# A change to a kernel

A Trainium2 kernel in raw Bass. Each change is traced through the code before it is run; then its result is given, and at the end why.

## The inputs

From the reference program:

~~~python
kernel_name = 'mk_sandwich_d1_jaxref_r8_dd99a0'
~~~

The reference program's inputs, by name, type and shape:

~~~text
L0_attn_hidden_states: float32 [16, 512, 128]
L0_attn_Wq: float32 [128, 1024]
L0_attn_Wk: float32 [128, 256]
L0_attn_Wv: float32 [128, 256]
L0_attn_Wo: float32 [1024, 128]
L0_attn_Wg1: float32 [128, 16]
L0_attn_Wg2: float32 [16, 256]
L0_attn_bg2: float32 [256]
L0_attn_g_norm_weight: float32 [64]
L0_ffn_router_w: float32 [8, 128]
L0_ffn_router_b: float32 [8]
L0_ffn_gate_w: float32 [8, 512, 128]
L0_ffn_up_w: float32 [8, 512, 128]
L0_ffn_down_w: float32 [8, 128, 512]
~~~

## The kernel

This version passes the check below. Parts that the changes do not touch are left out, as marked.

~~~python
from contextlib import ExitStack
import numpy as np
import concourse.bass as bass
from concourse import mybir
P = 128
F32 = mybir.dt.float32
U32 = mybir.dt.uint32
I32 = mybir.dt.int32
BF16 = mybir.dt.bfloat16
ALU = mybir.AluOpType
ACT = mybir.ActivationFunctionType
LOG_EXP = "natural_log_exp_and_others"
SILU = "silu_and_others"
AX = mybir.AxisListType.X
D = 64
C = 64
HID = 128
LOW = 16
PAIRS = 2
R = 4
E = 8
FF = 512
FB = FF // P
ROWS = 256
XW = HID + 2
NORM_EPS = 1e-6
LN_EPS = 1e-5
GATE_NORMALIZER = 16.0
C_IDENT, C_MASK, C_TRI, C_IOTA = 0, 128, 192, 320
C_EPS_HEAD, C_EPS_LN, C_BASE = 328, 329, 330
C_ONES = C_BASE + 8
C_GOAL = C_ONES + 8
C_PAD = C_GOAL + 8
# ... lines 34 to 40 stand in the diff
C_RW = C_GN + 1
C_RB = C_RW + E
C_HALF = C_RB + E
C_LEAST = C_HALF + 2
C_END = C_LEAST + E
def build(nc, x, wq, wk, wv, wo, wg, wgate, wup, wdown, consts, out):
    S, L, _ = x.shape
    NC = L // C
    NT = L // P
    T = S * L
    CAP = T + ROWS
    TILES = 2 * T // ROWS + E - 1 + LAST_LEAST
    TC = T // P // TJ
    ctx = ExitStack()
    with ctx:
        def sb(name, shape, dt=F32):
            return ctx.enter_context(nc.sbuf_tensor(name, shape, dt))
        def ps(name, shape):
            return ctx.enter_context(nc.psum_tensor(name, shape, F32))
        def sem(name):
            return ctx.enter_context(nc.semaphore(name))
        xs_dram = nc.dram_tensor("expert_rows", (E * CAP + ROWS, XW), F32).ap()
        ys_dram = nc.dram_tensor("expert_out", (2 * T + ROWS, HID), F32).ap()
        x1_dram = nc.dram_tensor("after_attention", (T, HID), F32).ap()
        cst = sb("cst", [P, C_END])
        wq_sb = sb("wq_sb", [P, PAIRS, R, P])
        wk_sb = sb("wk_sb", [P, PAIRS, P])
        wv_sb = sb("wv_sb", [P, 2 * PAIRS * D])
        wo_sb = sb("wo_sb", [P, PAIRS * R, HID])
# ... lines 70 to 74 left out
        wdown_sb = sb("wdown_sb", [P, E, FB, HID])
# ... lines 76 to 89 left out
        xa = sb("xa", [P, NT, HID])
        xr = sb("xr", [P, NT, HID])
        xn = sb("xn", [P, NT, HID])
        xnT = sb("xnT", [P, L])
        arena = sb("arena", [P, TC, TJ, HID])
        flat = arena[:].rearrange("p n j h -> p (n j h)")
# ... lines 96 to 119 left out
        an = sb("an", [P, NT, HID])
        x1 = sb("x1", [P, NT, HID])
# ... lines 122 to 128 left out
        both = sb("both", [P, NT, E], BF16)
        place = sb("place", [P, NT, E])
        base = sb("base", [P, E])
        placed = sb("placed", [P, 2, NT, E])
        rowf = sb("rowf", [P, 2, NT])
        rowi = sb("rowi", [P, 2, NT], U32)
        last_rowi = sb("last_rowi", [P, 2, NT], U32)
        diff = sb("diff", [P, NT])
        ediff = sb("ediff", [P, NT])
        den = sb("den", [P, NT])
        gts = sb("gts", [P, 2, NT])
        goal = sb("goal", [P, 2, NT])
        later = sb("later", [P, 2, NT])
        cnt = sb("cnt", [P, E])
        cnt_i = sb("cnt_i", [P, E], I32)
        til_i = sb("til_i", [P, E], I32)
        til = sb("til", [P, E])
        cum = sb("cum", [P, E])
        cum_i = sb("cum_i", [P, E], U32)
        end_i = sb("end_i", [P, E], U32)
        xt = sb("xt", [P, 2, XW])
        tail_next = sb("tail_next", [P, 2, 2])
        tail = sb("tail", [P, 2, 2])
        xtT = sb("xtT", [P, ROWS])
        y = sb("y", [P, 2, HID])
        sil = kJ[:].rearrange("p n j -> p (n j)").rearrange("p (f n) -> p f n", f=FB)
        hT = vJ[:].rearrange("p n a j -> p (n a j)")[:, 0:FB * ROWS].rearrange("p (f n) -> p f n", f=FB)
        tst = sb("tst", [P, 2, TJ, 6])
# ... lines 157 to 164 stand in the diff
        ya = pieces(qT[:].rearrange("p a n r c -> p (a n r c)"), kT[:].rearrange("p n a j -> p (n a j)"),
                    aT[:].rearrange("p n a j -> p (n a j)"), S_mid[:].rearrange("p n a j -> p (n a j)"))
        yb = pieces(wgate_sb[:].rearrange("p e f -> p (e f)"), wup_sb[:].rearrange("p e f -> p (e f)"))
        pS = ps("pA", [P, 2, PAIRS * R * C])
        pA = [pS[:, n, :].rearrange("p (a c) -> p a c", a=PAIRS) for n in range(2)]
        pR = ps("pO", [P, 2, 4 * P])
        pO = [pR[:, n, :].rearrange("p (k v) -> p k v", v=P) for n in range(2)]
        pJ = [ps(f"pJ{n}", [P, 512]) for n in range(2)]
        pT = ps("pT", [P, 512])
# ... lines 174 to 179 stand in the diff
        key_bank = [pO[0][:].rearrange("p k v -> p (k v)"), pO[1][:].rearrange("p k v -> p (k v)")]
        UPTO = [4, NC - 1]
        merge_bank = [pW[:, 0:HID], pJ[0][:, 0:HID], pW[:, 0:HID], pW[:, 0:HID]]
        def gate_bank(j, p):
            return pO[p][:].rearrange("p k v -> p (k v)") if at_start(j) else pJ[0][:]
        def state_turn(n):
            c = n // 2 - 1 if n % 2 == 0 and n >= 2 else None
            return c
        block = ctx.enter_context(nc.Block())
        tail_ready = sem("tail_ready")
        goal_ready = sem("goal_ready")
        copied = sem("copied")
        last_copied = sem("last_copied")
        tail_next_ready = sem("tail_next_ready")
        tail_kept = sem("tail_kept")
        y_free = sem("y_free")
# ... lines 196 to 206 stand in the diff
        kv_in = sem("kv_in")
        q_in = sem("q_in")
        rest_in = sem("rest_in")
        nbg2_made = sem("nbg2_made")
        scan_made = sem("scan_made")
        blank_made = sem("blank_made")
        own_ready = sem("own_ready")
        zeros_made = sem("zeros_made")
        const_made = sem("const_made")
        xa_in = sem("xa_in")
        xr_in = sem("xr_in")
        x1_out = sem("x1_out")
        xn_stat = sem("xn_stat")
        xn_rstd = sem("xn_rstd")
        xn_lnv = sem("xn_lnv")
        xn_ready = sem("xn_ready")
        xnT_psum = sem("xnT_psum")
        xnT_ready = sem("xnT_ready")
        w12_psum = sem("w12_psum")
        w12_ready = sem("w12_ready")
        z_psum = sem("z_psum")
        absz_ready = sem("absz_ready")
        relz_ready = sem("relz_ready")
        ez_ready = sem("ez_ready")
        lz_ready = sem("lz_ready")
        gate_ready = sem("gate_ready")
        run_ready = sem("run_ready")
# ... lines 234 to 295 left out
        tail_in = sem("tail_in")
# ... lines 297 to 308 left out
        c_lnv = sem("c_lnv")
        c_rstd = sem("c_rstd")
        c_norm = sem("c_norm")
        c_res = sem("c_res")
# ... lines 313 to 318 left out
        def settle(eng):
            eng.sem_inc(settled, 1)
# ... lines 321 to 324 left out
        def wide(ap, *shape):
            return ap.to_broadcast(list(shape))
# ... lines 327 to 329 left out
        BIG = [(wgate_sb, wgate), (wup_sb, wup), (wdown_sb, wdown)]
        ysum = ys_dram[0:2 * T].rearrange("(k p n m) h -> k n p (m h)", k=2, p=P, m=TJ)
        @block.sync
        def _(sp):
# ... lines 334 to 342 left out
            for dst, src in BIG:
                sp.dma_start(dst[:], src).then_inc(tail_in, 16)
            def sequence(i, ahead, last=False):
# ... lines 346 to 352 left out
                if last:
# ... lines 354 to 356 left out
                    for e in range(E):
                        first = sp.value_load(end_i[0:1, e:e + 1], min_val=e * CAP, max_val=e * CAP + T - L)
                        sp.dma_start(xs_dram[bass.ds(first, PAD_ROWS * P)].rearrange("(p a) h -> p a h", p=P),
# ... lines 360 to 375 left out
            def load_rows(first):
                sp.dma_start(xt[:], xs_dram[bass.ds(first, ROWS)].rearrange("(t p) h -> p t h", p=P))\
                  .then_inc(xt_in, 16)
            def load_tile(e, t):
                sp.wait_ge(xt_psum, FIRST + t)
                settle(sp)
                sp.wait_ge(tail_next_ready, FIRST + t)
                settle(sp)
                if e == 0:
                    load_rows(t * ROWS)
                else:
                    load_rows(nc.s_assert_within(
                        (t - ends[e - 1]) * ROWS + e * CAP, min_val=e * CAP, max_val=(e + 1) * CAP - ROWS,
                        skip_runtime_bounds_check_because="tile t of expert e lies in its own rows"))
            for e in range(E):
                with sp.Fori(0 if e == 0 else ends[e - 1], ends[e]) as t:
                    load_tile(e, t)
            total = ends[E - 1]
            sp.wait_ge(xt_psum, FIRST + total)
            settle(sp)
            sp.wait_ge(tail_next_ready, FIRST + total)
            settle(sp)
            load_rows(E * CAP)
            sp.wait_ge(xt_in, total * 16 + 16)
            settle(sp)
            ob = out.rearrange("s l h -> (s l) h").rearrange("(p n m) h -> n p (m h)", p=P, m=TJ)
            sp.wait_ge(y_out, total * 32)
            settle(sp)
# ... lines 404 to 413 stand in the diff
        def _(pe):
            mm, tr = nc.tensor.matmul, nc.tensor.transpose
            def norm_transposes(j, routed=False):
                pe.wait_ge(xn_ready, j * NT + NT)
                if routed:
                    pe.wait_ge(an_ready, (j - 1) * NT)
                for t in range(NT):
                    last = tr(pW[:, t * P:(t + 1) * P], xn[:, t, :], ident)
                last.then_inc(xnT_psum, 1)
            def gate_weights():
                mm(pT[:, 0:PAIRS * P], wg_sb[:, 0:P], wg_sb[:, P:P + PAIRS * P], start=True, stop=True)\
                    .then_inc(w12_psum, 1)
            def gate_logits(j, p):
                if p == 0:
                    pe.wait_ge(xnT_ready, j + 1)
                elif not at_start(j):
                    pe.wait_ge(relz_ready, j * 2 + 1)
                mm(gate_bank(j, p), w12_sb[:, p, :], xnT[:], start=True, stop=True).then_inc(z_psum, 1)
            def project_keys(j, routed=False):
                if not at_start(j):
                    pe.wait_ge(relz_ready, j * 2 + 2)
                if not at_start(j):
                    pe.wait_ge(an_ready, j * NT - 2)
                for p in range(PAIRS):
                    if p == 1 and routed:
                        pe.wait_ge(base_ready, FIRST + j - 1)
# ... lines 440 to 465 left out
            def state_updates(j):
# ... lines 467 to 469 left out
                for c in range(NC - 1):
                    for p in range(PAIRS):
                        for h in range(2):
                            rows = slice(p * C, p * C + C)
# ... lines 474 to 476 left out
            def scores(i, c):
# ... lines 478 to 482 left out
                for n in (c, c + 1):
                    for p in range(PAIRS):
                        for h in range(2):
                            rows = slice(h * D, h * D + D)
# ... lines 487 to 552 left out
            def router_transposes(i, n, rows, tiles=WHOLE):
                pe.wait_ge(x1n_ready, FIRST + i * NT + tiles[-1] + 1)
                for t in tiles:
                    last = tr(pJ[1][:, t * P:(t + 1) * P], rows[:, 0, t, 0:HID], ident)
# ... lines 557 to 603 left out
                key_transposes(i + 1)
                merge_heads(i, NT - 1, True)
                state_updates(i + 1)
                project_queries(i + 1)
            turn(0, False)
            with pe.Fori(1, S - 1) as i:
                turn(i, True)
            chunks(S - 1, False, True)
            pe.wait_ge(base_ready, FIRST + S - 1)
            router_transposes(S - 1, S - 1, last_rows, HALVES[0])
            out_transposes(S - 1, NC - 1)
            logits(S - 1, HALVES[0])
            merge_heads(S - 1, NT - 1, False)
            ranks(S - 1, HALVES[0])
            pe.wait_ge(base_ready, FIRST + S)
            router_transposes(S - 1, S, last_rows, HALVES[1])
            logits(S, HALVES[1])
            ranks(S, HALVES[1])
            def rows_transposed(t):
                pe.wait_ge(xt_in, t * 16 + 16)
                for k in range(2):
                    last = tr(pT[:, k * P:(k + 1) * P], xt[:, k, 0:HID], ident)
                last.then_inc(xt_psum, 1)
            pe.wait_ge(tail_in, 16 * len(BIG))
            pe.wait_ge(counts_ready, 1)
            bank = [pA[0][:].rearrange("p a c -> p (a c)"), pA[1][:].rearrange("p a c -> p (a c)"),
                    pJ[0][:], pJ[1][:]]
# ... lines 631 to 636 stand in the diff
                    for f in range(FB):
                        pe.wait_ge(h_ready, FIRST + t * FB)
                        mm(bank[f][:, 0:ROWS], wgate_sb[:, e, f * P:(f + 1) * P], xtT[:], start=True, stop=True)
                        mm(bank[f][:, ROWS:2 * ROWS], wup_sb[:, e, f * P:(f + 1) * P], xtT[:],
                           start=True, stop=True).then_inc(up_psum, 1)
                    rows_transposed(t + 1)
                    pe.wait_ge(y_ready, FIRST + t * 2)
                    for f in range(FB):
                        pe.wait_ge(h_ready, FIRST + t * FB + f + 1)
                        for k in range(2):
                            last = mm(ybank[k], hT[:, f, k * P:(k + 1) * P], wdown_sb[:, e, f, :],
                                      start=(f == 0), stop=(f == FB - 1))
                    last.then_inc(y_psum, 1)
            halves = [slice(0, W // 2), slice(W // 2, W)]
            def lower_experts(n):
                pe.wait_ge(a_in[n], 16)
                if n == 0:
                    pe.wait_ge(h_ready, FIRST + ends[E - 1] * FB)
                elif n == 2:
                    pe.wait_ge(xt_ready, ends[E - 1] + 1)
# ... lines 657 to 664 stand in the diff
                pe.wait_ge(b_in[n], 16)
                for half in range(2):
                    mm(eight[n % DEEP * 2 + half], ident, yb[n][:, halves[half]], start=False, stop=True)\
                        .then_inc(c_sum, 1)
            for n in range(DEEP):
                lower_experts(n)
            for n in range(DEEP):
                upper_experts(n)
            for n in range(DEEP, TC):
                lower_experts(n)
                upper_experts(n)
        @block.scalar
        def _(act):
            a = nc.scalar.activation
            def eps(col):
                return cst[:, col:col + 1]
            def norm_rstd(j):
                act.wait_ge(xn_stat, j * 2 * NT + 2 * NT)
                a(lnv[:, 0, :], mv[:, 0, :, 1], ACT.Ln, bias=eps(C_EPS_LN)).then_inc(xn_lnv, 1)
                act.wait_ge(xn_lnv, j + 1)
                a(rstd[:, 0, :], lnv[:, 0, :], ACT.Exp, scale=-0.5).then_inc(xn_rstd, 1)
            def norm_T(j):
                act.wait_ge(xnT_psum, j + 1)
                a(xnT[:], pW[:], ACT.Copy).then_inc(xnT_ready, 1)
            def gates(j, p):
                gate_abs(j, p)
                gate_relu(j, p)
            def gate_abs(j, p):
# ... lines 693 to 695 left out
                a(absz[:, p, :], gate_bank(j, p), ACT.Abs, bias=bg2_sb[:, p:p + 1]).then_inc(absz_ready, 1)
            def gate_relu(j, p):
                a(relz[:, p, :], gate_bank(j, p), ACT.Relu, scale=-1.0, bias=nbg2_sb[:, p:p + 1])\
# ... lines 699 to 702 left out
            def gate_exp(j, p):
                act.wait_ge(absz_ready, j * 2 + p + 1)
                a(absz[:, p, :], absz[:, p, :], ACT.Exp, scale=-1.0).then_inc(ez_ready, 1)
            def gate_log(j, p):
                act.wait_ge(ez_ready, j * 2 + p + 1)
                a(absz[:, p, :], absz[:, p, :], ACT.Ln, bias=1.0).then_inc(lz_ready, 1)
# ... lines 709 to 711 left out
            def key_decays(j, p):
                act.wait_ge(rel_ready, j * 2 + p + 1)
                a(shrink[:, p, :], rel[:, p, :], ACT.Exp, scale=1.0 / GATE_NORMALIZER).then_inc(decay_ready, 1)
            def query_decays(j, p):
                a(grow[:, p, :], rel[:, p, :], ACT.Exp, scale=-1.0 / GATE_NORMALIZER).then_inc(decay_ready, 1)
            def steps_of(j):
                act.wait_ge(steplog_ready, j + 1)
                a(step[:, :, 0:NC - 1], step_log[:, :, 0:NC - 1], ACT.Exp,
                  scale=-1.0 / GATE_NORMALIZER).then_inc(step_ready, 1)
            def values(j, groups=range(NT // 2)):
                for g in groups:
                    act.wait_ge(v_psum, j * 2 + g + 1)
                    tiles = vJ[:, 4 * g:4 * g + 4, :, :].rearrange("p (t o) q d -> p t o q d", o=2)
                    for odd in range(2):
                        came = slice(odd * C, odd * C + C)
                        for p in range(PAIRS):
                            goes = slice(p * C, p * C + C)
                            a(tiles[goes, :, odd, :, p * D:p * D + D],
                              pA[g][came, :, :].rearrange("p t (q h d) -> p t q h d", h=2, d=D)[:, :, p, :, :],
                              ACT.Copy).then_inc(v_ready, 1)
# ... lines 732 to 735 left out
            def head_scale(i, c):
                act.wait_ge(ss_ready, i * NC + c + 1)
                a(lnss[:, c % 2, :], ss[:, c % 2, :], ACT.Ln, scale=1.0 / D, bias=eps(C_EPS_HEAD))\
                    .then_inc(lnss_ready, 1)
                act.wait_ge(lnss_ready, i * NC + c + 1)
                a(rs[:, c % 2, :], lnss[:, c % 2, :], ACT.Exp, scale=-0.5).then_inc(rs_ready, 1)
            def out_T(i, c):
                act.wait_ge(ot_psum, i * NC + c + 1)
                a(oT[:, (c // 2) % 2, :, c % 2, :], pT[:].rearrange("p (b c) -> p b c", c=C), ACT.Copy,
                  scale=gn_sb[:, 0:1]).then_inc(ot_ready, 1)
            def merged_rstd(i, t):
                act.wait_ge(w_stat, (i * NT + t) * 2 + 2)
                a(lnv[:, 1, t:t + 1], mv[:, 1, t, 1:2], ACT.Ln, bias=eps(C_EPS_LN)).then_inc(w_lnv, 1)
                act.wait_ge(w_lnv, i * NT + t + 1)
                a(rstd[:, 1, t:t + 1], lnv[:, 1, t:t + 1], ACT.Exp, scale=-0.5).then_inc(w_rstd, 1)
# ... lines 751 to 787 left out
            def router_rstd(i, n, tiles=WHOLE):
                part = slice(tiles[0], tiles[-1] + 1)
                act.wait_ge(r_aggr, i * NT + tiles[-1] + 1)
                a(lnv[:, 2, part], mv[:, 2, part, 1], ACT.Ln, bias=eps(C_EPS_LN)).then_inc(r_lnv, 1)
                act.wait_ge(r_lnv, n + 1)
                a(rstd[:, 2, part], lnv[:, 2, part], ACT.Exp, scale=-0.5).then_inc(r_rstd, 1)
            def router_T(n, tiles=WHOLE):
                act.wait_ge(x1nT_psum, n + 1)
                a(x1nT[:, tiles[0]:tiles[-1] + 1, :].rearrange("p t j -> p (t j)"),
                  pJ[1][:, tiles[0] * P:(tiles[-1] + 1) * P], ACT.Copy).then_inc(x1nT_ready, 1)
            def router_exp(n, tiles=WHOLE):
                part = slice(tiles[0], tiles[-1] + 1)
                act.wait_ge(diff_ready, n + 1)
                a(ediff[:, part], diff[:, part], ACT.Exp).then_inc(ediff_ready, 1)
            def copy_last_rows(tiles):
                part = slice(tiles[0], tiles[-1] + 1)
                act.wait_ge(x1n_ready, FIRST + (S - 1) * NT + tiles[-1] + 1)
                a(last_rows[:, 1, part, 0:HID], last_rows[:, 0, part, 0:HID], ACT.Copy).then_inc(last_copied, 1)
# ... lines 806 to 848 left out
            a(xtT[:], pT[:, 0:ROWS], ACT.Copy).then_inc(xt_ready, 1)
            def tile(t, fetch=None):
                for f in range(FB):
                    act.wait_ge(up_psum, t * FB + f + 1)
                    act.wait_ge(h_ready, FIRST + t * FB)
                    a(sil[:, f, :], bank[f][:, 0:ROWS], ACT.Silu).then_inc(silu_ready, 1)
                act.wait_ge(xt_psum, FIRST + t + 2)
                a(xtT[:], pT[:, 0:ROWS], ACT.Copy).then_inc(xt_ready, 1)
                if fetch is not None:
                    fetch()
                act.wait_ge(y_psum, FIRST + t + 1)
                act.wait_ge(y_free, FIRST + t)
                act.wait_ge(tail_kept, FIRST + t + 1)
                for k in range(2):
                    a(y[:, k, :], pO[k][:, 0, :], ACT.Copy, scale=tail[:, k, 0:1]).then_inc(y_ready, 1)
            x1b = x1_dram.rearrange("(p n j) h -> n p j h", p=P, j=TJ)
            act.wait_ge(x1_out, FIRST + 16 * S)
            def after_attention(n):
                act.dma_start(arena[:, n, :, :], x1b[n]).then_inc(x1_back, 16)
            def lower_rows(u):
                for n in range(u * NT, u * NT + NT):
                    act.dma_start(ya[n], ysum[0, n]).then_inc(a_in[n], 16)
            for n in range(TC):
                tile(n, lambda n=n: after_attention(n))
            lower = act.value_load(cum_i[0:1, E - 2:E - 1], min_val=T // ROWS, max_val=TILES - LAST_LEAST)
            with act.Fori(TC, lower) as t:
                tile(t)
            tile(lower)
            for u in range(1, LAST_LEAST):
                tile(lower + u, lambda u=u: lower_rows(u - 1))
            with act.Fori(lower + LAST_LEAST, total) as t:
                tile(t)
            act.preload_act_table_set(LOG_EXP)
            def row_rstd(n):
                act.wait_ge(c_stat, (n + 1) * 2 * TJ)
# ... lines 884 to 900 stand in the diff
            def norm_stats(j):
                dve.wait_ge(xa_in, j * 16 + 16)
                if not at_start(j):
                    dve.wait_ge(xn_ready, j * NT)
                for t in range(NT):
                    v.bn_stats(st[:, 0, t, :], xa[:, t, :]).then_inc(xn_stat, 1)
                dve.wait_ge(xn_stat, j * 2 * NT + NT)
                settle(dve)
                for t in range(NT):
                    v.bn_aggr(mv[:, 0, t, :], st[:, 0, t, :]).then_inc(xn_stat, 1)
            def gate_scan(j, p):
                dve.wait_ge(gate_ready, j * 2 + p + 1)
                v.tensor_tensor_scan(run[:, p, :], in_chunk[:], relz[:, p, :], 0.0, ALU.mult, ALU.add)\
                    .then_inc(run_ready, 1)
            def gate_steps(j):
                dve.wait_ge(rel_ready, j * 2 + 2)
                mid = C // 2 - 1
                rn = run[:].rearrange("p a (n c) -> p a n c", c=C)
                ln = rel[:].rearrange("p a (n c) -> p a n c", c=C)
                v.tensor_tensor(step_log[:, :, 0:NC - 1], ln[:, :, 0:NC - 1, C - 1], rn[:, :, 1:NC, mid], ALU.add)\
                    .then_inc(steplog_ready, 1)
            def keys(j):
                for p in range(PAIRS):
                    dve.wait_ge(decay_ready, j * 4 + 2 * p + 1)
                    dve.wait_ge(k_psum, j * 2 + p + 1)
                    v.scalar_tensor_tensor(
                        out=kT[:, :, p, :], in0=pJ[p][:].rearrange("p (n c) -> p n c", c=C), scalar=0.0,
                        in1=shrink[:, p, :].rearrange("p (n c) -> p n c", c=C),
                        op0=ALU.max, op1=ALU.mult).then_inc(k_ready, 1)
# ... lines 930 to 935 left out
            def query(j, b):
                dve.wait_ge(decay_ready, j * 4 + 4)
                dve.wait_ge(q_psum, j * 8 + b + 1)
                v.scalar_tensor_tensor(
                    out=qT[:, b // R, :, b % R, :], in0=four[b % 4].rearrange("p (n c) -> p n c", c=C),
                    scalar=0.0, in1=grow[:, b // R, :].rearrange("p (n c) -> p n c", c=C),
                    op0=ALU.max, op1=ALU.mult).then_inc(q_ready, 1)
            def state(j, c):
# ... lines 944 to 948 left out
                else:
                    dve.wait_ge(raw_ready, j * (NC - 1) + c)
                    for p in range(PAIRS):
                        ins = v.scalar_tensor_tensor(
                            out=S_raw[:, c, p, :], in0=S_raw[:, c - 1, p, :],
                            scalar=step[:, p, c - 1:c], in1=came[:, p, :], op0=ALU.mult, op1=ALU.add)
# ... lines 955 to 969 left out
            def mask(i, c):
                dve.wait_ge(a_psum, i * (NC // 2) + c // 2 + 1)
                half = slice(c % 2 * R * C, (c % 2 + 1) * R * C)
                v.tensor_tensor(
                    aT[:, c % 2, :, :].rearrange("p h (r c) -> p h r c", c=C),
                    pS[:, :, half].rearrange("p h (r c) -> p h r c", c=C),
                    wide(causal.unsqueeze(1).unsqueeze(1), P, 2, R, C), ALU.mult).then_inc(a_ready, 1)
            def head_norm(i, c, last=False):
                dve.wait_ge(sq_ready, i * NC + c + 1)
                v.tensor_reduce(ss[:, c % 2, :], sq[:, c % 2, :].rearrange("p (n d) -> p n d", d=D), AX, ALU.add)\
# ... lines 980 to 985 left out
                v.tensor_tensor(
                    on[:, c % 2, :, :].rearrange("p k (h d) -> p (k h) d", d=D),
                    pO[c % 2][:].rearrange("p k (h d) -> p (k h) d", d=D),
                    wide(rs[:, c % 2, :].unsqueeze(2), P, 8, D), ALU.mult).then_inc(on_ready, 1)
# ... lines 990 to 999 left out
            def merged_apply(i, t):
                dve.wait_ge(w_rstd, i * NT + t + 1)
                dve.wait_ge(x1_ready, FIRST + i * NT)
                v.tensor_scalar(an[:, t, :], merge_bank[t], mv[:, 1, t, 0:1], rstd[:, 1, t:t + 1],
                                ALU.subtract, ALU.mult).then_inc(an_ready, 1)
# ... lines 1005 to 1048 left out
            def last_residual(t):
# ... lines 1050 to 1054 left out
                v.tensor_tensor(x1[:, t, :], an[:, t, :], xr[:, t, :], ALU.add).then_inc(x1_ready, 1)
            def last_norm(n, tiles):
                dve.wait_ge(r_rstd, n + 1)
                for t in tiles:
                    v.tensor_scalar(last_rows[:, 0, t, 0:HID], x1[:, t, :], mv[:, 2, t, 0:1], rstd[:, 2, t:t + 1],
                                    ALU.subtract, ALU.mult).then_inc(x1n_ready, 1)
            def choose(i, n, tiles=WHOLE):
                part = slice(tiles[0], tiles[-1] + 1)
                m = len(tiles)
                dve.wait_ge(logit_psum, n + 1)
                v.tensor_tensor(logit[:, part, :],
                                pJ[1][:, tiles[0] * E:(tiles[-1] + 1) * E].rearrange("p (t e) -> p t e", e=E),
                                wide(rb_sb.unsqueeze(1), P, m, E), ALU.add).then_inc(logit_ready, 1)
# ... lines 1068 to 1075 left out
                v.tensor_tensor(diff[:, part], top[:, part, 1], top[:, part, 0], ALU.subtract).then_inc(diff_ready, 1)
# ... lines 1077 to 1079 left out
                for k in range(2):
                    v.tensor_tensor(pick[:, k, part, :], wide(iota8.unsqueeze(1), P, m, E),
                                    wide(top_f[:, part, k:k + 1], P, m, E), ALU.is_equal).then_inc(pick_ready, 1)
                dve.wait_ge(pick_ready, n * 2 + 2)
                v.tensor_tensor(both[:, part, :], pick[:, 0, part, :], pick[:, 1, part, :], ALU.add)\
# ... lines 1085 to 1088 left out
            def weigh(n, rows, tiles=WHOLE):
                part = slice(tiles[0], tiles[-1] + 1)
                dve.wait_ge(ediff_ready, n + 1)
                v.tensor_scalar(den[:, part], ediff[:, part], 1.0, None, ALU.add).then_inc(den_ready, 1)
# ... lines 1093 to 1095 left out
                v.tensor_tensor(gts[:, 1, part], gts[:, 0, part], ediff[:, part], ALU.mult).then_inc(g2_ready, 1)
                dve.wait_ge(later_ready, n * 2 + 2)
                v.scalar_tensor_tensor(out=rows.bitcast(U32)[:, :, part, HID + 1], in0=later[:, :, part],
                                       scalar=float(T), in1=goal[:, :, part], op0=ALU.mult, op1=ALU.add)\
                    .then_inc(tail_ready, 1)
                dve.wait_ge(g2_ready, n + 1)
                v.tensor_copy(rows[:, :, part, HID], gts[:, :, part]).then_inc(tail_ready, 1)
            def next_goals(n):
                dve.wait_ge(tail_ready, n * 2 + 2)
                v.tensor_scalar(goal[:], goal[:], float(L), None, ALU.add).then_inc(goal_ready, 1)
            def places(n, rows_at, tiles=WHOLE):
                part = slice(tiles[0], tiles[-1] + 1)
# ... lines 1108 to 1110 left out
                v.tensor_tensor(place[:, part, :],
                                pJ[1][:, tiles[0] * E:(tiles[-1] + 1) * E].rearrange("p (t e) -> p t e", e=E),
                                wide(base[:].unsqueeze(1), P, m, E), ALU.add).then_inc(place_ready, 1)
                dve.wait_ge(place_ready, n + 1)
                v.tensor_tensor(base[:], base[:], pJ[1][:, NT * E:(NT + 1) * E], ALU.add).then_inc(base_ready, 1)
                v.tensor_tensor(placed[:, :, part, :], pick[:, :, part, :],
                                wide(place[:, part, :].unsqueeze(1), P, 2, m, E), ALU.mult).then_inc(placed_ready, 1)
                dve.wait_ge(placed_ready, n + 1)
                v.tensor_reduce(rowf[:, :, part], placed[:, :, part, :], AX, ALU.add).then_inc(rowf_ready, 1)
# ... lines 1120 to 1123 left out
            v.tensor_scalar(nbg2_sb[:], bg2_sb, -1.0, None, ALU.mult).then_inc(nbg2_made, 1)
            dve.wait_ge(xn_rstd, 1)
            for t in range(NT):
                v.tensor_scalar(xn[:, t, :], xa[:, t, :], mv[:, 0, t, 0:1], rstd[:, 0, t:t + 1],
                                ALU.subtract, ALU.mult).then_inc(xn_ready, 1)
# ... lines 1129 to 1135 left out
            v.tensor_copy(zeros[:].bitcast(U32)[:, :, HID + 1], cst[:, C_PAD:C_PAD + PAD_ROWS]).then_inc(const_made, 1)
            dve.wait_ge(scan_made, 2)
            mid = C // 2 - 1
            for p in range(PAIRS):
                dve.wait_ge(lz_ready, p + 1)
                dve.wait_ge(relz_ready, p + 1)
                v.tensor_tensor(relz[:, p, :], relz[:, p, :], absz[:, p, :], ALU.add).then_inc(gate_ready, 1)
# ... lines 1143 to 1145 left out
                v.tensor_tensor(rel[:, p, :].rearrange("p (n c) -> p n c", c=C), r3,
                                wide(r3[:, :, mid:mid + 1], P, NC, C), ALU.subtract).then_inc(rel_ready, 1)
# ... lines 1148 to 1157 left out
            turn(0, False)
            with dve.Fori(1, S - 1) as i:
                turn(i, True)
            chunks(S - 1, False, True)
            choose(S - 1, S - 1, HALVES[0])
            merged_stats(S - 1, NT - 1)
            places(S - 1, last_rowi, HALVES[0])
            merged_apply(S - 1, NT - 1)
            last_residual(NT - 1)
            router_stats(S - 1, HALVES[1])
            weigh(S - 1, last_rows, HALVES[0])
            last_norm(S, HALVES[1])
            choose(S - 1, S, HALVES[1])
            weigh(S, last_rows, HALVES[1])
            places(S, last_rowi, HALVES[1])
            steps = [0]
            def link(ins):
                steps[0] += 1
                ins.then_inc(dve_step, 1)
                dve.wait_ge(dve_step, steps[0])
            dve.wait_ge(base_ready, FIRST + S + 1)
            link(v.tensor_tensor(cnt[:], base[:], cst[:, C_BASE:C_BASE + E], ALU.subtract))
            link(v.tensor_scalar(cnt[:], cnt[:], float(ROWS - 1), None, ALU.add))
            link(v.tensor_copy(cnt_i[:], cnt[:]))
            link(v.tensor_scalar(til_i[:], cnt_i[:], ROWS.bit_length() - 1, None, ALU.arith_shift_right))
            link(v.tensor_copy(til[:], til_i[:]))
            link(v.tensor_tensor(til[:], til[:], cst[:, C_LEAST:C_LEAST + E], ALU.max))
# ... lines 1185 to 1190 stand in the diff
            bank = [pA[0][:].rearrange("p a c -> p (a c)"), pA[1][:].rearrange("p a c -> p (a c)"),
                    pJ[0][:], pJ[1][:]]
            with dve.Fori(0, total) as t:
                for f in range(FB):
                    dve.wait_ge(silu_ready, t * FB + f + 1)
                    if f == 0:
                        dve.wait_ge(y_psum, FIRST + t)
                    v.tensor_tensor(hT[:, f, :], bank[f][:, ROWS:2 * ROWS], sil[:, f, :], ALU.mult)\
                        .then_inc(h_ready, 1)
                dve.wait_ge(y_free, FIRST + t)
                dve.wait_ge(tail_next_ready, FIRST + t + 1)
                v.tensor_copy(tail[:].bitcast(U32), tail_next[:].bitcast(U32)).then_inc(tail_kept, 1)
                dve.wait_ge(tail_kept, FIRST + t + 1)
                dve.wait_ge(xt_in, t * 16 + 32)
                v.tensor_copy(tail_next[:].bitcast(U32), xt[:, :, HID:XW].bitcast(U32)).then_inc(tail_next_ready, 1)
            def row_stats(n):
                for half in range(2):
                    dve.wait_ge(c_sum, 2 * n + half + 1)
                    for j in range(half * NT, half * NT + NT):
# ... lines 1210 to 1238 stand in the diff
            def norm_apply(j):
                pool.wait_ge(xn_rstd, j + 1)
                settle(pool)
                if not at_start(j):
                    pool.wait_ge(xnT_psum, j)
                    settle(pool)
                for t in range(NT):
                    g.tensor_scalar(xn[:, t, :], xa[:, t, :], mv[:, 0, t, 0:1], rstd[:, 0, t:t + 1],
                                    ALU.subtract, ALU.mult).then_inc(xn_ready, 1)
            def gate_sum(j, p):
                pool.wait_ge(lz_ready, j * 2 + p + 1)
                settle(pool)
                pool.wait_ge(relz_ready, j * 2 + p + 1)
                settle(pool)
                g.tensor_tensor(relz[:, p, :], relz[:, p, :], absz[:, p, :], ALU.add).then_inc(gate_ready, 1)
            def gate_relative(j, p):
                pool.wait_ge(run_ready, j * 2 + p + 1)
                settle(pool)
                if not at_start(j):
                    pool.wait_ge(decay_ready, j * 4 - 2 + 2 * p)
                    settle(pool)
                mid = C // 2 - 1
                r3 = run[:, p, :].rearrange("p (n c) -> p n c", c=C)
                g.tensor_tensor(rel[:, p, :].rearrange("p (n c) -> p n c", c=C), r3,
                                wide(r3[:, :, mid:mid + 1], P, NC, C), ALU.subtract).then_inc(rel_ready, 1)
            def router_norm(i):
                pool.wait_ge(r_rstd, i + 1)
                settle(pool)
                for t in range(NT):
                    g.tensor_scalar(x1n[:, 0, t, 0:HID], x1[:, t, :], mv[:, 2, t, 0:1], rstd[:, 2, t:t + 1],
                                    ALU.subtract, ALU.mult).then_inc(x1n_ready, 1)
            def mids(j, merging=None, after={}):
                pool.wait_ge(step_ready, j + 1)
                settle(pool)
                g.tensor_tensor(own_step[:, :, 0:NC - 1, :], wide(step[:, :, 0:NC - 1].unsqueeze(3), P, PAIRS, NC - 1, 2),
                                wide(own_half.unsqueeze(1).unsqueeze(1), P, PAIRS, NC - 1, 2), ALU.mult)\
# ... lines 1275 to 1277 left out
                for c in range(NC - 1):
                    pool.wait_ge(raw_ready, j * (NC - 1) + c + 1)
                    settle(pool)
                    g.tensor_tensor(S_mid[:, c + 1, :, :].rearrange("p a (h v) -> p a h v", h=2),
                                    wide(S_raw[:, c, :, :].unsqueeze(2), P, PAIRS, 2, D),
                                    wide(own_step[:, :, c, :].unsqueeze(3), P, PAIRS, 2, D), ALU.mult)\
# ... lines 1284 to 1288 left out
            def residual(i, t):
# ... lines 1290 to 1298 left out
                g.tensor_tensor(x1[:, t, :], an[:, t, :], xr[:, t, :], ALU.add).then_inc(x1_ready, 1)
            def copy_rows(i):
                pool.wait_ge(x1n_ready, FIRST + i * NT + NT)
                settle(pool)
                g.tensor_copy(x1n[:, 1, :, 0:HID], x1n[:, 0, :, 0:HID]).then_inc(copied, 1)
# ... lines 1304 to 1365 left out
            turn(0, False, True)
            mids(1, 0)
            def turn_and_mids(i):
                turn(i, True, True)
                mids(i + 1, i, {2: (2, 0), 3: (2, 1), 4: (3, 0), 5: (3, 1)})
            turn_and_mids(1)
            with pool.Fori(2, S - 1) as i:
                turn_and_mids(i)
            turn(S - 1, True, False)
            for t in range(NT):
                for k in range(2):
                    if t > 0:
                        pool.wait_ge(late[k], t * 16)
                        settle(pool)
                    scatter(t, k, late[k])
            pool.wait_ge(pad_out, 16 * (E + 1))
            for n, tiles in enumerate(HALVES):
                scatter_last(n, tiles)
            pool.wait_ge(counts_ready, 1)
            total = pool.value_load(cum_i[0:1, E - 1:E], min_val=E, max_val=TILES)
            with pool.Fori(0, total) as t:
                pool.wait_ge(y_ready, FIRST + t * 2 + 2)
                settle(pool)
                for k in range(2):
                    g.indirect_dma_start(
                        out=ys_dram, in_=y[:, k, :], in_offset=None,
                        out_offset=bass.IndirectOffsetOnAxis(ap=tail[:, k, 1:2].bitcast(U32), axis=0))\
# ... lines 1393 to 1426 stand in the diff
    g = {n.removeprefix("L0_"): np.asarray(a) for n, a in inputs.items()}
    x = np.ascontiguousarray(g["attn_hidden_states"])
    cap = x.shape[0] * x.shape[1] + ROWS
    c = np.zeros((P, C_END), np.float32)
    c[:, C_IDENT:C_IDENT + P] = np.eye(P)
    c[:, C_MASK:C_MASK + C] = np.tile(np.triu(np.ones((C, C))), (2, 1))
    c[:, C_TRI:C_TRI + P] = np.triu(np.ones((P, P)), 1)
    c[:, C_IOTA:C_IOTA + E] = np.arange(E)
    c[:, C_EPS_HEAD] = D * NORM_EPS
    c[:, C_EPS_LN] = LN_EPS
    c[:, C_BASE:C_BASE + E] = np.arange(E) * cap
    c[:, C_ONES:C_ONES + E] = 1
    tokens = x.shape[0] * x.shape[1]
    c[:, C_GOAL:C_GOAL + 8] = np.arange(P)[:, None] + np.tile(np.arange(4) * P, 2)
    c[:, C_PAD:C_PAD + PAD_ROWS] = 2 * tokens + np.arange(P * PAD_ROWS).reshape(P, PAD_ROWS) % ROWS
    c[:, C_BG:C_BG + PAIRS] = g["attn_bg2"].reshape(PAIRS, P).T
    c[:, C_GN] = np.concatenate([g["attn_g_norm_weight"]] * 2)
    c[:, C_RW:C_RW + E] = g["ffn_router_w"].T
    c[:, C_HALF:C_HALF + 2] = np.repeat(np.eye(2), D, axis=0)
    c[:, C_LEAST:C_LEAST + E] = [1] * (E - 1) + [LAST_LEAST]
    c[:, C_RB:C_RB + E] = g["ffn_router_b"].reshape(1, E)
    arrays = {
        "x": x,
        "wq": g["attn_Wq"].reshape(HID, PAIRS, 2, R, D).transpose(0, 1, 3, 2, 4).reshape(HID, PAIRS, R, P),
        "wk": g["attn_Wk"].reshape(HID, PAIRS, P),
        "wv": g["attn_Wv"],
        "wo": g["attn_Wo"].reshape(PAIRS, 2, R, D, HID).transpose(1, 3, 0, 2, 4).reshape(P, PAIRS * R, HID),
# ... lines 1454 to 1456 left out
        "wdown": g["ffn_down_w"].reshape(E, HID, FB, P).transpose(3, 0, 2, 1),
# ... lines 1458 to 1466 left out
~~~

## The check

Each version is built for the chip and then run in the instruction-level simulator with its race detector on. The run must end, and the outputs must be finite and agree with the reference within bounds. A version can fail by a data race, a semaphore race, a deadlock, NaN or inf, wrong values, a read of memory that it has not written, or a refusal by the build. The simulator fills memory that was never written with NaN and refuses most reads of bytes that still belong to an earlier tile.

## Change 1, to the kernel above

~~~diff
--- before.py
+++ after.py
@@ -34,7 +34,7 @@
 PAD_ROWS = 6
 TJ = 8
 DEEP = 4
-ACT_TILES = 6
+ACT_TILES = [6, 7, 6, 7, 6, 7, 6, 3]
 LAST_LEAST = 3
 C_BG = C_PAD + PAD_ROWS
 C_GN = C_BG + PAIRS
@@ -157,8 +157,7 @@
         tmv = sb("tmv", [P, DEEP, TJ, 2])
         tln = sb("tln", [P, 2, TJ])
         trs = sb("trs", [P, DEEP, TJ])
-        tmr = sb("tmr", [P, 2, TJ])
-        toff = sb("toff", [P, DEEP, TJ])
+        down_sum = sb("down_sum", [P, E * FB])
         W = TJ * HID
         def pieces(*homes):
             return [home[:, k * W:(k + 1) * W] for home in homes for k in range(home.shape[1] // W)]
@@ -174,6 +173,12 @@
         pW = ps("pW", [P, 512])
         eight = [pA[0][:].rearrange("p a c -> p (a c)"), pA[1][:].rearrange("p a c -> p (a c)"), pJ[0][:], pJ[1][:],
                  pW[:], pT[:], pO[0][:].rearrange("p k v -> p (k v)"), pO[1][:].rearrange("p k v -> p (k v)")]
+        def by_act(n):
+            return sum(ACT_TILES[:n])
+        def added(n):
+            return -(-ACT_TILES[n] // NT)
+        def by_dve(n):
+            return n * TJ - by_act(n)
         def sum_of(n, j):
             return eight[n % DEEP * 2 + j // NT][:, j % NT * HID:(j % NT + 1) * HID]
         four = [pA[0][:].rearrange("p a c -> p (a c)"), pA[1][:].rearrange("p a c -> p (a c)"), pJ[0][:], pJ[1][:]]
@@ -196,11 +201,10 @@
         a_in = [sem(f"a_in{n}") for n in range(TC)]
         b_in = [sem(f"b_in{n}") for n in range(TC)]
         later_ready = sem("later_ready")
-        c_mr = sem("c_mr")
-        c_last = sem("c_last")
+        down_summed = sem("down_summed")
         c_norm_v = sem("c_norm_v")
         x1_back = sem("x1_back")
-        c_off = sem("c_off")
+        down_centred = sem("down_centred")
         settled = sem("settled")
         vJ_zero = sem("vJ_zero")
         first_in = sem("first_in")
@@ -404,10 +408,8 @@
             for n in range(TC):
                 sp.dma_start(yb[n], ysum[1, n]).then_inc(b_in[n], 16)
             for n in range(TC):
-                if n < TC - 1:
-                    sp.wait_ge(c_res, 2 * n + 2)
-                else:
-                    sp.wait_ge(c_last, 2)
+                sp.wait_ge(c_res, sum(added(m) for m in range(n + 1)))
+                sp.wait_ge(c_norm_v, by_dve(n + 1))
                 sp.dma_start(ob[n], ya[n]).then_inc(c_out, 16)
             sp.wait_ge(c_out, TC * 16)
         @block.tensor
@@ -631,6 +633,7 @@
             ybank = [pO[0][:, 0, :], pO[1][:, 0, :]]
             ends = [pe.value_load(cum_i[0:1, e:e + 1], min_val=e + 1, max_val=TILES) for e in range(E)]
             rows_transposed(0)
+            pe.wait_ge(down_centred, 1)
             for e in range(E):
                 with pe.Fori(0 if e == 0 else ends[e - 1], ends[e]) as t:
                     pe.wait_ge(xt_ready, t + 1)
@@ -657,8 +660,8 @@
                 elif n == 3:
                     pe.wait_ge(y_ready, FIRST + ends[E - 1] * 2)
                 elif n >= DEEP:
-                    pe.wait_ge(c_norm, (n - DEEP + 1) * ACT_TILES)
-                    pe.wait_ge(c_norm_v, (n - DEEP + 1) * (TJ - ACT_TILES))
+                    pe.wait_ge(c_norm, by_act(n - DEEP + 1))
+                    pe.wait_ge(c_norm_v, by_dve(n - DEEP + 1))
                 for half in range(2):
                     mm(eight[n % DEEP * 2 + half], ident, ya[n][:, halves[half]], start=True, stop=False)
             def upper_experts(n):
@@ -884,17 +887,16 @@
                 a(tln[:, n % 2, :], tmv[:, n % DEEP, :, 1], ACT.Ln, bias=eps(C_EPS_LN)).then_inc(c_lnv, 1)
                 act.wait_ge(c_lnv, n + 1)
                 if n >= DEEP:
-                    act.wait_ge(c_norm_v, (n - DEEP + 1) * (TJ - ACT_TILES))
+                    act.wait_ge(c_norm_v, by_dve(n - DEEP + 1))
                 a(trs[:, n % DEEP, :], tln[:, n % 2, :], ACT.Exp, scale=-0.5).then_inc(c_rstd, 1)
             row_rstd(0)
             for n in range(TC):
                 if n + 1 < TC:
                     row_rstd(n + 1)
-                act.wait_ge(c_off, n + 1)
-                for j in (*range(NT, ACT_TILES), *range(NT)):
+                act.wait_ge(c_rstd, n + 1)
+                for j in range(ACT_TILES[n]):
                     a(ya[n][:, j * HID:(j + 1) * HID], sum_of(n, j),
-                      ACT.Identity, scale=trs[:, n % DEEP, j:j + 1], bias=toff[:, n % DEEP, j:j + 1])\
-                        .then_inc(c_norm, 1)
+                      ACT.Copy, scale=trs[:, n % DEEP, j:j + 1]).then_inc(c_norm, 1)
         @block.vector
         def _(dve):
             v = nc.vector
@@ -1185,6 +1187,13 @@
             link(v.tensor_tensor_scan(cum[:], ones_row, til[:], 0.0, ALU.mult, ALU.add))
             v.tensor_copy(cum_i[:], cum[:]).then_inc(counts_ready, 1)
             dve.wait_ge(counts_ready, 1)
+            down = wdown_sb[:].rearrange("p e f h -> p (e f) h")
+            dve.wait_ge(tail_in, 16 * len(BIG))
+            v.tensor_reduce(down_sum[:], down, AX, ALU.add).then_inc(down_summed, 1)
+            dve.wait_ge(down_summed, 1)
+            v.scalar_tensor_tensor(
+                out=down, in0=wide(down_sum[:].unsqueeze(2), P, E * FB, HID), scalar=-1.0 / HID,
+                in1=down, op0=ALU.mult, op1=ALU.add).then_inc(down_centred, 1)
             dve.wait_ge(xt_in, 16)
             v.tensor_copy(tail_next[:].bitcast(U32), xt[:, :, HID:XW].bitcast(U32)).then_inc(tail_next_ready, 1)
             total = dve.value_load(cum_i[0:1, E - 1:E], min_val=E, max_val=TILES)
@@ -1210,29 +1219,22 @@
                         v.bn_stats(tst[:, n % 2, j, :], sum_of(n, j)).then_inc(c_stat, 1)
                 dve.wait_ge(c_stat, n * 2 * TJ + TJ)
                 if n >= DEEP:
-                    dve.wait_ge(c_off, n - DEEP + 1)
+                    dve.wait_ge(c_lnv, n - DEEP + 1)
                 for j in range(TJ):
                     v.bn_aggr(tmv[:, n % DEEP, j, :], tst[:, n % 2, j, :]).then_inc(c_stat, 1)
             def normalise(n):
                 dve.wait_ge(c_rstd, n + 1)
-                dve.wait_ge(c_norm, n * ACT_TILES + ACT_TILES - NT)
-                for j in range(ACT_TILES, TJ):
-                    v.tensor_scalar(ya[n][:, j * HID:(j + 1) * HID], sum_of(n, j), tmv[:, n % DEEP, j, 0:1],
-                                    trs[:, n % DEEP, j:j + 1], ALU.subtract, ALU.mult).then_inc(c_norm_v, 1)
+                for j in (*range(max(NT, ACT_TILES[n]), TJ), *range(ACT_TILES[n], NT)):
+                    v.scalar_tensor_tensor(
+                        out=ya[n][:, j * HID:(j + 1) * HID], in0=sum_of(n, j), scalar=trs[:, n % DEEP, j:j + 1],
+                        in1=arena[:, n, j, :], op0=ALU.mult, op1=ALU.add).then_inc(c_norm_v, 1)
             row_stats(0)
             row_stats(1)
+            dve.wait_ge(x1_back, 16 * TC)
             for n in range(TC):
                 if n + 2 < TC:
                     row_stats(n + 2)
                 normalise(n)
-            n = TC - 1
-            dve.wait_ge(x1_back, 16 * TC)
-            rest = arena[:, n, :, :].rearrange("p j h -> p (j h)")
-            for half in (1, 0):
-                cols = slice(half * W // 2, half * W // 2 + W // 2)
-                dve.wait_ge(c_norm, n * ACT_TILES + (ACT_TILES - NT if half else ACT_TILES))
-                dve.wait_ge(c_norm_v, (n + 1) * (TJ - ACT_TILES))
-                v.tensor_tensor(ya[n][:, cols], ya[n][:, cols], rest[:, cols], ALU.add).then_inc(c_last, 1)
         @block.gpsimd
         def _(pool):
             g = nc.gpsimd
@@ -1393,34 +1395,17 @@
                         .then_inc(y_out, 16)
                 pool.wait_ge(y_out, t * 32 + 32)
                 pool.sem_inc(y_free, 1)
-            def offsets(n):
-                pool.wait_ge(c_rstd, n + 1)
-                settle(pool)
-                if n >= DEEP:
-                    pool.wait_ge(c_norm, (n - DEEP + 1) * ACT_TILES)
+            pool.wait_ge(x1_back, 16 * TC)
+            settle(pool)
+            for n in range(TC):
+                for first in range(0, ACT_TILES[n], NT):
+                    end = min(first + NT, ACT_TILES[n])
+                    cols = slice(first * HID, end * HID)
+                    pool.wait_ge(c_norm, by_act(n) + end)
                     settle(pool)
-                g.tensor_tensor(tmr[:, n % 2, :], tmv[:, n % DEEP, :, 0], trs[:, n % DEEP, :], ALU.mult)\
-                    .then_inc(c_mr, 1)
-                pool.wait_ge(c_mr, n + 1)
-                settle(pool)
-                g.tensor_scalar(toff[:, n % DEEP, :], tmr[:, n % 2, :], -1.0, None, ALU.mult).then_inc(c_off, 1)
-            def residuals(n):
-                for half in (1, 0):
-                    cols = slice(half * W // 2, half * W // 2 + W // 2)
-                    pool.wait_ge(c_norm, n * ACT_TILES + (ACT_TILES - NT if half else ACT_TILES))
-                    settle(pool)
-                    if half == 1:
-                        pool.wait_ge(c_norm_v, (n + 1) * (TJ - ACT_TILES))
-                        settle(pool)
                     g.tensor_tensor(ya[n][:, cols], ya[n][:, cols],
                                     arena[:, n, :, :].rearrange("p j h -> p (j h)")[:, cols], ALU.add)\
                         .then_inc(c_res, 1)
-            pool.wait_ge(x1_back, 16 * TC)
-            settle(pool)
-            offsets(0)
-            for n in range(TC - 1):
-                offsets(n + 1)
-                residuals(n)
 def kernel(**inputs):
     import concourse.bacc as _bacc
     from concourse.bass_utils import run_bass_kernel_spmd as _run
~~~

### Trace

1. The diff, hunk by hunk.
 - Constants: `ACT_TILES` becomes a list of eight.
 - SBUF: `tmr` and `toff` go, `down_sum` [P, 32] comes.
 - Helpers: `by_act`, `added`, `by_dve`.
 - Semaphores: `c_mr`, `c_last`, `c_off` go; `down_summed`, `down_centred` come.
 - SP: output waits on `c_res` and `c_norm_v`.
 - PE: waits `down_centred` before the experts; new thresholds in `lower_experts`.
 - ACT: waits `c_rstd`, order j = 0.., `Copy` with a scale.
 - DVE: centres `wdown_sb`; `row_stats` waits `c_lnv`; `normalise` is a fused multiply-add with `arena` and loses its `c_norm` wait; the last-tile block goes.
 - Pool: offsets go; residual adds cover only ACT's columns.

2. List length and counts. W = 1024. With NT = 4, L = 512 and NC = 8, the homes in `ya` give 4 + 1 + 1 + 2 = 8 pieces and those in `yb` give 4 + 4 = 8, so TC = 8 fits the list. `by_act` runs 0, 6, 13, 19, 26, 32, 39, 45, 48; `by_dve` runs 0, 2, 3, 5, 6, 8, 9, 11, 16. The final sum is 64 = 8·8. `added` is 2 seven times, then 1, so `c_res` ends at 15.

3. Is the algebra right? Each row of `wdown_sb` over h has its mean removed: `down_sum * (-1/HID) + down`. The expert output is linear in those rows, and the per-row gate scaling and the sum of two experts keep the mean at zero. LayerNorm then needs no subtraction, and `sum * rstd + x1` replaces `(sum - mean) * rstd + x1`. The uncentred value survives nowhere, since PE reads `wdown_sb` only in the expert loop. Values hold.

4. Is the centring ordered? DVE waits `tail_in` 48, the full count of three DMAs, then reduces, waits `down_summed` 1, then writes in place with identical output and `in1` positions. PE waits `down_centred` 1 before the loop. The scalar is an immediate, both SBUF inputs start at partition 0, and the shapes are [P, 32, 128]. DVE needs only `counts_ready` and the DMAs to get there, and PE's `rows_transposed(0)` needs nothing from this step, so no cycle forms.

5. Is `trs` safe? The Exp of n = 4 writes slot 0, read by ACT and DVE for tile 0. Its Ln waits `c_stat` 80, which needs `c_sum` for tile 4, which needs PE's `lower_experts(4)`, which waits `c_norm` 6 and `c_norm_v` 2. Both readers are finished. Every later n has the same chain. ACT's own read-after-write now has `act.wait_ge(c_rstd, n + 1)`.

6. `tln` and `tmv`. Ln 2 overwrites `tln[0]`; iteration 0 has already waited `c_rstd` 1, so Exp 0 is done. `tmv` now has one reader, Ln; `bn_aggr` for n = 4 waits `c_lnv` 1, that reader's completion. The mean column is no longer read by DVE or Pool. `tst` reuse is closed by the previous stats' wait `c_stat >= n*16+8`.

7. PSUM reuse by PE. `lower_experts(4)` overwrites the banks of tile 0 after 6 ACT and 2 DVE reads; tile 5 waits 13 and 3, tile 7 waits 26 and 6. All the reads of the tile being replaced are counted, and its statistics precede them through `c_rstd`. No write meets a read here.

8. Residuals and output. For n = 0 Pool waits `c_norm` 4, then 6; for n = 1, 10 and 13; for n = 7, 48 only. Columns are [0, 512), [512, 768) for n = 0. DVE writes the disjoint remainder and adds `arena` itself after `x1_back` 128. SP for n = 7 waits `c_res` 15 and `c_norm_v` 16. Every column is finished before its store.

9. Operands. ACT `Copy` with a [P, 1] scale from PSUM matches the kernel's use with `tail`. The new DVE instruction has one PSUM tensor input, one SBUF tensor input and an SBUF pointer scalar, all from partition 0. Legal. SBUF loses 64 + 128 bytes and gains 128.

10. PSUM banks shared by two readers. `sum_of(n, j)` puts j = 0..3 in one bank and j = 4..7 in the next, over all 128 partitions. Before, ACT took j = 4, 5 first and DVE waited `c_norm, n * ACT_TILES + ACT_TILES - NT`, so for n = 0 DVE touched the second bank only after ACT's two reads there; ACT then worked in the other bank. After the change ACT runs 0, 1, 2, 3, 4, 5 and DVE reads 6, 7 after only `dve.wait_ge(c_rstd, n + 1)`. Does any line order ACT's j = 4, 5 of tile 0 against DVE's j = 6, 7? Both start from `c_rstd` 1. DVE's other waits are `x1_back` and those in `row_stats(2)`: `c_sum` and `c_stat`, neither of which depends on ACT's tile 0 normalisation. Before its own reads of tile 0, ACT waits on nothing DVE does in `normalise(0)`. No edge in either direction.

11. Middle and last tiles. For n = 4, `lower_experts(6)` needs `c_norm` 19 only, which is tile 2's end, so `row_stats(6)` gives no edge to tile 4. For n = 7, DVE reads 4..7, then j = 3, in the bank where ACT reads 0, 1, 2; again only `c_rstd` 8 precedes both. The order `range(max(NT, ...), TJ)` first makes overlap less likely but orders nothing. The Trainium skill's PSUM page says a ScalarE read and a VectorE read in one bank and quadrant at once raise `PSUM_COLLISION`, with wrong data, even at disjoint columns.

12. Would the two meet in time? In the middle, `row_stats(n + 2)` delays DVE while ACT usually finishes tile n. At the end no statistics remain: DVE goes from tile 6 straight into tile 7, and its fifth read, j = 3, may fall near ACT's first reads of tile 7. A check by ordering meets it at tile 0; one by timing meets it, if at all, near the end. Whether the detector counts two reads as a conflict does not follow from the code.

13. Weighing. Centring, counts, buffer reuse and the output waits all close. The remaining fault is the removed `c_norm` wait, which leaves ACT and DVE reads of one PSUM bank unordered in every tile. The forecast is a bank conflict; the doubt is whether read against read is reported. Were it not, the version should run to matching values.

Verdict before the run: it fails with a data race (chance of passing: 48 in 100).

### Result

The version failed with a data race.

~~~text
PsumBankConflict: PSUM bank conflict (core 0): DVE READ(pA) and the earlier Activation READ(pA) both use PSUM bank 1, partitions 0-31, and nothing orders them: the earlier instruction is Activation instruction #1599 and engine DVE is only synchronized with Activation instructions through #1591.
Prior Instruction I-3108 : ACT Activation out=[dt.float32@qT_set+640:[[4096, 128], [1, 128]]] in=[dt.float32@pA_set+640:[[1024, 128], [1, 128]], 0, dt.float32@trs_set+5:[[32, 128], [1, 1]], 0] func=ActivationFunctionType.Copy  update:S[c_norm]++1
Current Instruction I-4202 : DVE TensorScalarPtr wait:S[c_rstd]>=1 out=[dt.float32@qT_set+768:[[4096, 128], [1, 128]]] in=[dt.float32@pA_set+768:[[1024, 128], [1, 128]], dt.float32@trs_set+6:[[32, 128], [1, 1]], dt.float32@arena_set+768:[[8192, 128], [1, 128]]] op0=AluOpType.mult reverse0=False op1=AluOpType.add reverse1=False apply_transpose=False is_tensor_scalar_addr=False is_scalar_tensor_tensor=True is_tensor_tensor_scan=False negate_second_output=False  update:S[c_norm_v]++1
~~~

## Trying a fix

Step 10 found this: `pA+640` is ACT's j = 5 of tile 0, `pA+768` DVE's j = 6, both in bank 1; the `c_rstd` wait syncs through #1591, not #1599. A repair needs a `c_norm` edge before DVE enters a bank ACT reads, tile 7's j = 3 included.

~~~diff
--- before.py
+++ after.py
@@ -1226,4 +1226,6 @@
                 dve.wait_ge(c_rstd, n + 1)
                 for j in (*range(max(NT, ACT_TILES[n]), TJ), *range(ACT_TILES[n], NT)):
+                    if j < NT or ACT_TILES[n] > NT:
+                        dve.wait_ge(c_norm, by_act(n + 1))
                     v.scalar_tensor_tensor(
                         out=ya[n][:, j * HID:(j + 1) * HID], in0=sum_of(n, j), scalar=trs[:, n % DEEP, j:j + 1],
~~~

For tiles 0 to 6 DVE now reads the second bank after all of ACT's reads of the tile. For tile 7, j = 4..7 share no bank with ACT, and j = 3 waits for `c_norm` 48. No cycle forms: ACT's tile n needs statistics of at most tile n + 1, issued before `normalise(n)`, and `c_norm_v` of earlier tiles. Pool, PE and SP thresholds keep their counts. What remains is a fault hidden behind this one, such as in the centring or the values. Chance of passing: 88 in 100.

The patched version passed the check.

The pass bears out the missing order. The message names tile 0 only, and no run tried tile 7's j = 3 on its own; its wait rests on the code. No other fault showed in the simulator, and the patched version was not run on a chip. A `c_norm` edge was not the only possible repair: ACT waiting on `c_norm_v` before it enters the shared bank would order the reads too. It cures the fault. But in tiles 0 to 6 it gives up the overlap of DVE's reads with ACT's j = 0 to 3. Reading ACT's second bank first, with DVE's threshold and Pool's `by_act(n) + end` recounted, could keep it.

## Why change 1 failed

The deciding rule is in the message and on the Trainium skill's PSUM page: two engines must not access one bank and quadrant together, reads included. The page reports ScalarE and VectorE reads mostly returning wrong data in a collision, so on a chip the outputs could be wrong whenever these reads overlap. How often they overlap was not measured.

Before the change, ACT's second-bank-first order and DVE's `c_norm` wait protected these lines together.

The trace in hindsight. The forecast was right, and step 10 decided it.

Step 11 names only the `c_norm` 19 wait of `lower_experts(6)`; the `c_norm_v` 5 wait beside it does not order tile 4 either, so the finding stands.

Step 13 blames "the removed `c_norm` wait" alone, but ACT's order matters equally. With j = 0 first, the old threshold of 2 in tile 0 would cover only j = 0 and 1. The patched version keeps that order and therefore waits for the whole of ACT's tile, `by_act(n + 1)`.

Step 12's open doubt is settled: read against read is reported, by ordering, at tile 0. Its remark that "ACT usually finishes tile n" was a timing guess.

To carry over. When work on a PSUM tile is re-split between ScalarE and VectorE, map each engine's reads to banks and quadrants and find the semaphore that orders every shared bank and quadrant, even for reads of disjoint columns. A count protects only the pieces that the producer's loop order has finished by then.
